# A change to a kernel

A Trainium2 kernel in raw Bass. Each change is traced through the code before it is run; then its result is given, and at the end why.

## The inputs

From the reference program:

~~~python
kernel_name = 'mk_perceiver_d2_seqx_r2_29f6d4'
~~~

The reference program's inputs, by name, type and shape:

~~~text
x: float32 [8, 64, 512]
ctx_1024: float32 [8, 1601, 512]
L0_xattn_W: float32 [512, 512]
L0_xattn_b: float32 [512]
L0_attn_time_decay: float32 [512]
L0_attn_time_first: float32 [512]
L0_attn_time_mix_k: float32 [512]
L0_attn_time_mix_v: float32 [512]
L0_attn_time_mix_r: float32 [512]
L0_attn_Wk: float32 [512, 512]
L0_attn_Wv: float32 [512, 512]
L0_attn_Wr: float32 [512, 512]
L0_attn_Wo: float32 [512, 512]
L0_ffn_controller: float32 [512, 16, 4]
L0_ffn_f1: float32 [512, 16, 4, 64]
L0_ffn_f2: float32 [16, 4, 64, 512]
L0_ffn_bias: float32 [16, 4, 64]
L1_xattn_Wq: float32 [512, 512]
L1_xattn_Wk: float32 [512, 512]
L1_xattn_Wv: float32 [512, 512]
L1_xattn_Wp: float32 [512, 512]
L1_xattn_bp: float32 [512]
L1_attn_Wq: float32 [512, 512]
L1_attn_Wk: float32 [512, 512]
L1_attn_Wv: float32 [512, 512]
L1_attn_Wo: float32 [512, 512]
L1_ffn_weight_q: int8 [512, 512]
L1_ffn_weight_scale: float32 [512]
L1_ffn_bias: float32 [512]
~~~

## The kernel

This version passes the check below. Parts that the changes do not touch are left out, as marked.

~~~python
from contextlib import ExitStack
import concourse.bass as bass
from concourse import mybir
ALU = mybir.AluOpType
ACT = mybir.ActivationFunctionType
AX = mybir.AxisListType
F32 = mybir.dt.float32
BF16 = mybir.dt.bfloat16
P = 128
B, T, D = 8, 64, 512
NC = D // P
NT = B * T // P
# ... lines 13 to 19 left out
NE, ES, ESZ = 16, 4, 64
E = NE * ES
EP = E // 2
G = B * T // NE
LN_EPS = 1e-5
# ... lines 25 to 34 left out
PIECE_TILE = (0, 4, 8, 10, KT_N)
# ... lines 36 to 44 left out
def projections():
    jobs = []
# ... lines 47 to 52 left out
def attention(jobs):
    jobs = list(jobs)
# ... lines 55 to 71 left out
def numbered(steps, first=0):
    jobs = [x for x in steps if x[0] not in "soh"]
# ... lines 74 to 78 left out
def at4(steps, b):
    if steps is FIRST4:
        return AT_FIRST4, 0
    return (AT_LAST4 if steps is LAST4 else AT_BATCH4), b * N_BATCH4 + N_FIRST4
def mid_jobs():
    jobs = []
# ... lines 85 to 100 stand in the diff
        add(f"sel{tt}", 4, "da")
# ... lines 102 to 112 stand in the diff
    add("y5", 4, "d")
    add("xqt", 4, "da")
    add("y6", 4, "d")
    return jobs
JOBS = mid_jobs()
JOB = {(name, i): n for n, (name, i, _) in enumerate(JOBS)}
MID = 4
def build(nc, x, ctx_, W0, vecs, Wk, Wv, Wr, Wo, ctrl, f1, f2, Wq4, Wk4, Wv4,
# ... lines 121 to 123 left out
    def natural(w):
        return w.rearrange("(ec p) d -> p ec d", p=P)
    with ExitStack() as es:
# ... lines 127 to 131 left out
        def sem(name):
            if name not in sems:
                sems[name] = es.enter_context(nc.semaphore(name))
            return sems[name]
# ... lines 136 to 138 left out
        R3 = sb("R3", [P, 4, NC, D])
        LT = sb("LT", [P, NC, B * T])
        Z = sb("Z", [P, 2, NC * D])
        X = sb("X", [P, NT, D])
        LN = sb("LN", [P, NT, D])
# ... lines 144 to 147 left out
        mv2 = sb("mv2", [P, NT, 2])
        var = sb("var", [P, NT])
        sd = sb("sd", [P, NT])
        rstd = sb("rstd", [P, NT])
# ... lines 152 to 158 left out
        ewk = sb("ewk", [P, 3 * NC])
# ... lines 160 to 167 left out
        def view(a, n, *dims):
            v = R[:, a:a + n]
            if len(dims) == 2:
                return v.rearrange("p (a b) -> p a b", b=dims[1])
            if len(dims) == 3:
                return v.rearrange("p (a b c) -> p a b c", b=dims[1], c=dims[2])
            return v
# ... lines 175 to 184 left out
        def inc(ins, name, by=1):
            return ins.then_inc(sem(name), by)
        def bank(name, i):
            return BK[JOB[name, i] % MID]
        def filled(name, i):
            j = JOB[name, i]
            return sem(f"mid_full{j % MID}"), j // MID + 1
        def readout(name, i):
            j = JOB[name, i]
            return sem(f"mid_read{j % MID}"), j // MID + 1
# ... lines 195 to 199 left out
        def transposes(pe, name, i, blocks):
            bk = open_bank(pe, name, i)
            for k, (src, rows, cols) in enumerate(blocks):
                last = pe.transpose(bk[0:cols, k * P:k * P + rows], src, ident[0:rows, 0:rows])
            last.then_inc(filled(name, i)[0], 1)
        def product(pe, name, i, lhs, rhs, n=512, rows=P):
            bk = open_bank(pe, name, i)
            for k in range(NC):
                last = pe.matmul(bk[0:rows, 0:n], lhs(k), rhs(k), start=k == 0, stop=k == NC - 1)
            last.then_inc(filled(name, i)[0], 1)
        def evacuate(eng, me, name, dst):
            for j, (n, i, who) in enumerate(JOBS):
                if n == name and who == me:
                    eng.wait_ge(*filled(name, i))
                    o, src = dst(i)
                    ins = eng.tensor_copy(o, src) if me == "d" else eng.copy(o, src)
                    ins.then_inc(readout(name, i)[0], 1)
        def all_read(pe, name, n):
            for i in range(n):
                pe.wait_ge(*readout(name, i))
        def b4(bk):
# ... lines 221 to 233 stand in the diff
        permx = Z[:, 0, 1280:1280 + 512].rearrange("p (a k) -> p a k", k=32)
# ... lines 235 to 242 stand in the diff
        keys = [view(u * batch4, KW, NC, MP) for u in range(2)]
        vals = [view(u * batch4 + KW, CTXW, KT_N, D) for u in range(2)]
        free4 = 2 * batch4
        low = [R[:, free4 + k * 2048:free4 + (k + 1) * 2048] for k in range(2)]
        wraw = R3[:, 0], R3[:, 2]
        low_r = [float32r(f"low{k}", free4 + k * 2048) for k in range(2)]
# ... lines 249 to 255 stand in the diff
        p4 = Z[:, 1, 0:M]
        on = Z[:, 1, M + 1:M + 1 + 256].rearrange("p (a n) -> p a n", n=HD)
        bprow = Z[:, 1, 0:D]
        lnw = LN.rearrange("p a d -> p (a d)")
# ... lines 260 to 277 left out
        xq = view(4096, 2048, NT, D)
        wsrow = R3[:, 3, 0]
        bqrow = R3[:, 3, 1]
        y6 = view(6144, 2048, NT, D)
        block = es.enter_context(nc.Block())
        w0n, w0t = R3[:, 0], Z[:, 0].rearrange("p (a b) -> p a b", b=D)
        ext = R3[:, 1]
        gt = LT
# ... lines 286 to 295 stand in the diff
            for u in range(2):
                for w in range(2):
                    load_context(cn[u][w], 2 * u + w, f"cn{u}{w}_in")
            sp.wait_ge(*filled("g", 3))
            sp.wait_ge(*filled("exb", 0))
            for w, wt in enumerate((Wk, Wv, Wr, Wo)):
                inc(sp.dma_start(bt[w], natural(wt)), f"b{w}_in", 16)
            with sp.Fori(1, B // 4) as i:
                for u in range(2):
                    sp.wait_ge(sem("pv1"), 2 * i - 1 + u)
                    for w in range(2):
                        load_context(cn[u][w], 4 * i + 2 * u + w, f"cn{u}{w}_in")
            def store():
                inc(sp.dma_start(out, X[:, :, :]), "stored", 16)
                sp.wait_ge(sem("stored"), 16)
            if upto == 1:
# ... lines 312 to 325 stand in the diff
                sp.wait_ge(sem("cw_in"), 32)
                sp.wait_ge(sem("f2_in"), 16)
                sp.wait_ge(*readout("y2", 3))
                return store()
            if upto == 3:
                sp.wait_ge(*readout("y3", 3))
                return store()
            sp.wait_ge(*filled("inner", 3))
            inc(sp.dma_start(wraw[0], natural(Wk4)), "wk4_in", 16)
            inc(sp.dma_start(wraw[1], natural(Wv4)), "wv4_in", 16)
            sp.wait_ge(*filled("inter", 15))
# ... lines 337 to 346 left out
            def load_batch(b):
                for c in range(KC):
                    if c >= 2:
                        projected(b, c - 2)
# ... lines 351 to 356 stand in the diff
                load_batch(b)
            sp.wait_ge(sem("pv4"), B - 1)
            inc(sp.dma_start(wp4, natural(Wp4)), "wp4_in", 16)
            for w, wt in enumerate((Wq5, Wk5, Wv5, Wo5)):
                inc(sp.dma_start(dt[w], natural(wt)), f"d{w}_in", 16)
            inc(sp.dma_start(wq32, natural(wq)), "wq_in", 16)
            if upto == 4:
                sp.wait_ge(sem("wq_in"), 16)
                for w in range(4):
                    sp.wait_ge(sem(f"d{w}_in"), 16)
                sp.wait_ge(*readout("y4", 3))
                return store()
            sp.wait_ge(*filled("y4", 3))
            inc(sp.dma_start(wsrow, ws.unsqueeze(0).to_broadcast([P, D])), "row_in", 16)
            inc(sp.dma_start(bqrow, bq.unsqueeze(0).to_broadcast([P, D])), "row_in", 16)
            if upto == 5:
                sp.wait_ge(sem("wq_in"), 16)
                sp.wait_ge(sem("row_in"), 32)
                sp.wait_ge(*readout("y5", 3))
# ... lines 376 to 381 left out
        def _(pool):
# ... lines 383 to 386 left out
            for i in range(4):
                pool.wait_ge(*readout("g", i))
            inc(pool.tensor_copy(GP[:, :, :], gt[:, :, 0:P]), "gp")
            with pool.Fori(1, NT) as p:
                pool.wait_ge(sem("s1"), 4 * p + 2)
# ... lines 392 to 397 stand in the diff
                                   base=0, pattern=[[-16, 8]], channel_multiplier=1), "gmask")
            pool.wait_ge(sem("gmask"), 2)
            inc(pool.affine_select(out=gmask[:, :], in_=gmask[:, :], compare_op=ALU.is_ge, fill=0.0,
# ... lines 401 to 403 left out
            def spread_queries(dst, src):
                for j in range(4):
                    rows = slice(32 * j, 32 * j + 32)
# ... lines 407 to 415 left out
            for i in range(4):
                pool.wait_ge(*readout("q4", i))
            pool.wait_ge(*filled("ln3", 3))
# ... lines 419 to 427 left out
            pool.wait_ge(sem("qb"), B)
            for i in range(4):
                pool.wait_ge(*readout("q5", i))
# ... lines 431 to 433 left out
            with pool.Fori(0, 2) as g:
                pool.wait_ge(sem("s5"), 4 * g + 4)
                for w in range(4):
# ... lines 437 to 465 stand in the diff
                    if JOBS[JOB[f"sel{tt}", c]][2] == me:
                        eng.wait_ge(*filled(f"sel{tt}", c))
                        copy(sel[:, c, :, tt * 8:(tt + 1) * 8],
                             bank(f"sel{tt}", c)[:, :].rearrange("p (e g) -> p e g", g=8)
                             ).then_inc(readout(f"sel{tt}", c)[0], 1)
        def inter_dst(n):
            q, c = n // 4, n % 4
            return (intert[:, c, :, 16 * q:16 * q + 16],
                    bank("inter", n)[:, :].rearrange("p (e g) -> p g e", g=G))
        def steps4(eng, run):
            run(FIRST4, None, None)
            run(BATCH4, 0, 0)
            with eng.Fori(0, B // 2 - 1) as i:
                for u in (1, 0):
                    run(BATCH4, 2 * i + 2 - u, u)
            run(LAST4, B - 1, 1)
# ... lines 482 to 488 stand in the diff
                product(pe, "ex", ec, lambda k: w0t[:, k, ec * P:(ec + 1) * P], lambda k: LT[:, k, :])
            for i in range(4):
                pe.wait_ge(*readout("ex", i))
            pe.wait_ge(sem("w0_in"), 16)
            for dc in range(NC):
                product(pe, "g", dc, lambda k: w0n[:, k, dc * P:(dc + 1) * P], lambda k: ext[:, k, :])
            pe.wait_ge(sem("v_in"), 16)
            bk = open_bank(pe, "exb", 0)
# ... lines 497 to 500 left out
            last.then_inc(filled("exb", 0)[0], 1)
            for i in range(4):
                pe.wait_ge(*readout("g", i))
            pe.wait_ge(*readout("exb", 0))
            inc(pe.nop(), "s1", 2)
            with pe.Fori(0, B // 4) as i:
                for u in range(2):
                    p = 2 * i + u
                    def ctx_transposes(c):
                        for t in chunk_tiles(c):
                            n = tile_keys(t)
                            for w in range(2):
                                if c == 0 and t == 0:
                                    pe.wait_ge(sem(f"cn{u}{w}_in"), 32 * i + 32)
# ... lines 515 to 555 left out
                    inc(last, "pv1")
            if upto == 1:
                return
# ... lines 559 to 577 stand in the diff
            for k in range(NC):
                last = pe.matmul(bk[0:E, :], CW[:, k, :], LT[:, k, :], start=k == 0, stop=k == NC - 1)
            last.then_inc(filled("logit", 0)[0], 1)
            pe.wait_ge(sem("permt"), 1)
            transposes(pe, "permt", 0, [(permt[:, tt * P:(tt + 1) * P], E, P) for tt in range(NT)])
            for tt in range(NT):
                pe.wait_ge(sem("permb"), tt + 1)
                for c in range(NC):
                    bk = open_bank(pe, f"sel{tt}", c)
                    pe.matmul(bk[:, :], LN[:, tt, c * P:(c + 1) * P], permb[:, tt, :, :], start=True,
                              stop=True).then_inc(filled(f"sel{tt}", c)[0], 1)
            for tt in range(NT):
                all_read(pe, f"sel{tt}", NC)
            for q in range(4):
                pe.wait_ge(sem(f"f1_in{q}"), 16)
# ... lines 593 to 601 stand in the diff
                pe.wait_ge(*readout("inner", q))
# ... lines 603 to 617 stand in the diff
                for i in range(4):
# ... lines 619 to 627 stand in the diff
                product(pe, "q4", ec, lambda k: wq4[:, k, ec * P:(ec + 1) * P], lambda k: LT[:, k, :])
            for i in range(4):
                pe.wait_ge(*readout("q4", i))
# ... lines 631 to 641 left out
            def run4(steps, b, u):
# ... lines 643 to 650 left out
                for kind, x in steps:
                    job = kind, x
                    if kind == "k":
                        c, ec = x
# ... lines 655 to 657 left out
                        bk = bank4(job)
                        last = three_products(bk[:, 0:n], 0, slice(ec * P, (ec + 1) * P), c, slice(0, n), True)
                        done4(job, last)
                    elif kind == "v":
                        n, c = min(P, MP - x * P), piece_of(x)
                        bk, first = bank4(job), (x - PIECE_TILE[c]) * P
# ... lines 664 to 674 left out
                    elif kind == "pt":
                        pr, g = x
                        pe.wait_ge(sem("e4"), 32 * b + 4 * pr + g + 5)
                        bk = bank4(job)
# ... lines 679 to 683 left out
                    elif kind == "o":
                        if x == 0:
                            pe.wait_ge(sem("on4"), 2 * b + 2)
                        for t in range(KT_N):
# ... lines 688 to 691 left out
                            for r in range(2):
                                rows = slice(r * T, (r + 1) * T)
# ... lines 694 to 697 left out
                    elif kind == "ot":
# ... lines 699 to 701 left out
                                                on[:, 4 * x:4 * x + 4, :].rearrange("p a c -> p (a c)"), ident[:, :]))
            steps4(pe, run4)
            pe.wait_ge(sem("wp4_in"), 16)
# ... lines 705 to 715 stand in the diff
            for w, name in enumerate(("q5", "k5")):
                for ec in range(NC):
                    product(pe, name, ec, lambda k: dt[w][:, k, ec * P:(ec + 1) * P], lambda k: LT[:, k, :])
            for b in range(B):
                product(pe, "v5", b, lambda k: LT[:, k, b * T:(b + 1) * T], lambda k: dt[2][:, k, :], rows=T)
# ... lines 721 to 750 left out
            for i in range(2):
                pe.wait_ge(sem(f"pt5_read{i}"), B // 2 + 1)
            pe.wait_ge(sem("ot5_read"), B + 1)
# ... lines 754 to 761 left out
            for tt in range(NT):
                pe.wait_ge(*readout("xqt", tt))
# ... lines 764 to 772 stand in the diff
                dve.tensor_scalar(ext[:, i, :], bank("ex", i)[:, :], col["b0"][:, i:i + 1], None,
                                  ALU.add).then_inc(readout("ex", i)[0], 1)
            evacuate(dve, "d", "g", lambda i: (gt[:, i, :], bank("g", i)[:, :]))
            evacuate(dve, "d", "exb", lambda i: (exb[:, :], bank("exb", 0)[:, 0:NT]))
# ... lines 777 to 779 left out
            with dve.Fori(0, B // 4) as i:
                for u in range(2):
# ... lines 782 to 801 left out
                    for g in (0, 2):
                        dve.wait_ge(sem("pt1_full0"), 2 * p + g // 2 + 1)
                        last = dve.tensor_copy(pt1[:, 4 * g:4 * g + 4, :], b4(BK[2]))
                        inc(last, "pt1_read0")
                    dve.wait_ge(sem("e1"), p + 2)
                    inc(dve.reciprocal(rinv[:, 0:1], rs[:, 0:1]), "ri1")
                    dve.wait_ge(sem("ri1"), p + 1)
                    dve.wait_ge(sem("pv1"), p + 1)
                    xp = X[:, bass.ds(p, 1), :].rearrange("p a d -> p (a d)")
                    inc(dve.scalar_tensor_tensor(out=xp, in0=SC[:, 1536:2048], scalar=rinv[:, 0:1], in1=xp,
# ... lines 812 to 829 stand in the diff
                for c in range(NC):
# ... lines 831 to 870 stand in the diff
                              ALU.add).then_inc(readout("logit", 0)[0], 1)
            dve.wait_ge(*readout("logit", 0))
            lg = logit.rearrange("p (g t) -> p g t", t=NE)
            inc(dve.tensor_reduce(gmx[:, :], lg, AX.X, ALU.max), "gmx")
            dve.wait_ge(sem("gmx"), 1)
            inc(dve.tensor_tensor(permt.rearrange("p (g t) -> p g t", t=NE), lg,
                                  gmx[:, :].unsqueeze(2).to_broadcast([E, G, NE]), ALU.is_equal), "permt")
# ... lines 878 to 883 left out
            dve.wait_ge(*readout("permt", 0))
# ... lines 885 to 889 left out
            dve.wait_ge(*filled("sel3", 3))
            inc(dve.memset(inner, 0.0), "inner0")
            dve.wait_ge(sem("inner0"), 1)
            for q in range(4):
                dve.wait_ge(*filled("inner", q))
                pairs = bank("inner", q)[:, :].rearrange("p (j g) -> p j g", g=64)
                for r in range(2):
                    rows = slice(64 * r, 64 * r + 64)
                    dst = inner[rows, 8 * q:8 * q + 8, 32 * r:32 * r + 32]
                    inc(dve.tensor_tensor(dst, pairs[rows, :, 32 * r:32 * r + 32],
                                          fbias[rows, 8 * q:8 * q + 8].unsqueeze(2).to_broadcast([64, 8, G]),
                                          ALU.add), "inner_b")
                dve.wait_ge(sem("inner_b"), 2 * q + 2)
                dst = inner[:, 8 * q:8 * q + 8, :]
# ... lines 904 to 918 stand in the diff
            evacuate(dve, "d", "q4", lambda i: (qt[:, i, :], bank("q4", i)[:, :]))
            for n in range(RING4):
                inc(dve.nop(), f"read4_{n}", 1 + (n < SKIP4))
            inc(dve.nop(), "on4", 2)
            def run4(steps, b, u):
                at, before = at4(steps, b)
                nxt, nu = (0, 0) if steps is FIRST4 else (b + 1, 1 - u)
                def copied(x, dst, src):
# ... lines 927 to 934 left out
                for kind, x in steps:
                    if kind == "k":
                        c, ec = x
# ... lines 938 to 951 left out
                    elif kind == "o" and x == HP - 1:
# ... lines 953 to 958 left out
                        for r in range(2):
                            rows = slice(64 * r, 64 * r + 64)
                            inc(dve.tensor_tensor(on[rows, :, :], BK[3][rows, :].rearrange("p (a n) -> p a n", n=64)
                                                  [:, :, 32 * r:32 * r + 32],
                                                  rinv[rows, :].unsqueeze(2).to_broadcast([64, HP, HD]), ALU.mult), "on4")
                    elif kind == "ot":
                        copied((kind, x), ot[:, 2 * x:2 * x + 2, bass.ds(b * T, T)],
# ... lines 966 to 977 stand in the diff
            dve.wait_ge(sem("causal"), 3)
            with dve.Fori(0, 2) as g:
# ... lines 980 to 997 left out
                for w in range(4):
                    dve.wait_ge(sem("ri5"), 4 * g + w + 1)
                    dve.wait_ge(sem("pv5"), 4 * g + w + 1)
                    for r in range(2):
                        rows = slice(64 * r, 64 * r + 64)
                        inc(dve.tensor_tensor(on5[rows, w, :].rearrange("p (a n) -> p a n", n=HD),
                                              SC[rows, w * 512:(w + 1) * 512].rearrange("p (a n) -> p a n", n=64)
# ... lines 1005 to 1018 stand in the diff
                inc(dve.tensor_reduce(mx[:, tt:tt + 1], LN[:, tt, :], AX.X, ALU.max, apply_absolute_value=True), "amax")
            dve.wait_ge(sem("amax"), 4)
            inc(dve.tensor_scalar(mx[:, 4:8], mx[:, 0:4], Q_EPS, 1.0 / 127.0, ALU.max, ALU.mult), "xs")
            dve.wait_ge(sem("xs"), 1)
            inc(dve.reciprocal(nb[:, 0:4], mx[:, 4:8]), "xs")
# ... lines 1024 to 1034 left out
            evacuate(dve, "d", "xqt", lambda tt: (xqt[:, :, tt * P:(tt + 1) * P], b4(bank("xqt", tt))))
            for tt in range(NT):
                dve.wait_ge(*filled("y6", tt))
                dve.scalar_tensor_tensor(out=y6[:, tt, :], in0=bank("y6", tt)[:, :], scalar=mx[:, 4 + tt:5 + tt],
                                         in1=wsrow, op0=ALU.mult, op1=ALU.mult).then_inc(readout("y6", tt)[0], 1)
                dve.wait_ge(*readout("y6", tt))
                dve.wait_ge(sem("xbq"), tt + 1)
# ... lines 1042 to 1049 stand in the diff
                act.activation(ext[:, i, :], bank("ex", i)[:, :], ACT.Identity,
                               bias=col["b0"][:, i:i + 1]).then_inc(readout("ex", i)[0], 1)
            evacuate(act, "a", "g", lambda i: (gt[:, i, :], bank("g", i)[:, :]))
# ... lines 1053 to 1055 left out
            with act.Fori(0, B // 4) as i:
                for u in range(2):
# ... lines 1058 to 1069 left out
                    act.wait_ge(sem("pt1_full1"), 2 * p + 1)
                    inc(act.copy(pt1[:, 4:8, :], b4(BK[3])), "pt1_read1")
                    act.wait_ge(sem("pt1_full1"), 2 * p + 2)
# ... lines 1073 to 1084 stand in the diff
            for w in range(3):
                for c in range(NC):
# ... lines 1087 to 1120 stand in the diff
                at, before = at4(steps, b)
                nxt = 0 if steps is FIRST4 else b + 1
                def split_high(c):
                    n = NC * piece_n(c, 1)
                    act.wait_ge(sem(f"chunk_in{c % 2}"), 16 * (KC // 2 * nxt + c // 2 + 1))
                    inc(act.copy(high_r[c % 2][:, 0:n], low[c % 2][:, 0:n]), "high")
# ... lines 1127 to 1132 left out
                for kind, x in steps:
# ... lines 1134 to 1137 left out
                    elif kind == "pt":
# ... lines 1139 to 1142 left out
                        last = act.copy(pt4[g][:, 0:full, :], b4(BK[n])[:, 0:full, :])
                        if g == KC - 1:
                            last = act.copy(pt4[g][0:MR, full, :], BK[n][0:MR, full * P:(full + 1) * P])
                        inc(last, f"read4_{n}")
# ... lines 1147 to 1156 stand in the diff
            inc(act.nop(), "pt5_read0")
            inc(act.nop(), "pt5_read1")
            inc(act.nop(), "ot5_read")
            with act.Fori(0, 2) as g:
# ... lines 1161 to 1163 left out
                for w in range(4):
                    act.wait_ge(sem(f"pt5_full{w % 2}"), 2 * g + w // 2 + 1)
                    pairs = pt5[0:T, w, :, :].rearrange("p (a r) n -> p a r n", r=2)
                    for r in range(2):
                        last = act.copy(pairs[:, :, r, :], b4(BK[1 + w % 2])[r * T:(r + 1) * T, :, :])
                    inc(last, f"pt5_read{w % 2}")
                for w in range(4):
                    act.wait_ge(sem("ot5_full"), 4 * g + w + 1)
                    inc(act.copy(ot[:, :, bass.ds((4 * g + w) * T, T)],
# ... lines 1173 to 1179 stand in the diff
            "L0_attn_time_mix_r", "L0_ffn_bias"]
def laid_out(inputs):
    import numpy as np
    ctx = inputs["ctx_1024"]
    padded = np.concatenate([ctx, np.zeros((B, M % 2, D), ctx.dtype)], axis=1)
    pieces = [padded[:, PIECE_TILE[c] * P:][:, :piece_n(c, 1)] for c in range(KC)]
    ctx_t = np.concatenate([c.reshape(B, -1, NC, P).transpose(0, 3, 2, 1).reshape(B, P, -1) for c in pieces], axis=2)
# ... lines 1187 to 1204 left out
def kernel(**inputs):
# ... lines 1206 to 1210 left out
    for name, a in laid_out({name: np.asarray(a) for name, a in inputs.items()}).items():
        arrays[f"in_{name}"] = a
        args.append(nc.dram_tensor(f"in_{name}", a.shape, mybir.dt.from_np(a.dtype), kind="ExternalInput").ap())
    args.append(nc.dram_tensor("out_0", (B, T, D), F32, kind="ExternalOutput").ap())
# ... lines 1215 to 1217 left out
~~~

## The check

Each version is built for the chip and then run in the instruction-level simulator with its race detector on. The run must end, and the outputs must be finite and agree with the reference within bounds. A version can fail by a data race, a semaphore race, a deadlock, NaN or inf, wrong values, a read of memory that it has not written, or a refusal by the build. The simulator fills memory that was never written with NaN and refuses most reads of bytes that still belong to an earlier tile.

## Change 1, to the kernel above

~~~diff
--- before.py
+++ after.py
@@ -85,16 +85,21 @@
     def add(name, n, engines):
         for i in range(n):
             jobs.append((name, i, engines[i % len(engines)]))
-    add("ln0", 4, "da")
+    def add_normed(name, s):
+        for tt in range(NT):
+            jobs.append((name, tt, "d"))
+            if tt:
+                jobs.append((f"ln{s}", tt - 1, "a"))
+        jobs.append((f"ln{s}", NT - 1, "a"))
+    add("ln0", 4, "a")
     add("ex", 4, "da")
     add("g", 4, "da")
     add("exb", 1, "d")
-    add("ln1", 4, "da")
-    add("k", 4, "a")
-    add("v", 4, "d")
+    add("ln1", 4, "a")
+    for c in range(NC):
+        jobs += [("k", c, "a"), ("v", c, "d")]
     add("r", 4, "a")
-    add("y2", 4, "d")
-    add("ln2", 4, "da")
+    add_normed("y2", 2)
     add("logit", 1, "d")
     add("permt", 1, "a")
     for tt in range(4):
@@ -102,11 +107,9 @@
     add("inner", 4, "d")
     add("inter", 16, "da")
     add("intert", 16, "da")
-    add("y3", 4, "d")
-    add("ln3", 4, "da")
+    add_normed("y3", 3)
     add("q4", 4, "da")
-    add("y4", 4, "d")
-    add("ln4", 4, "da")
+    add_normed("y4", 4)
     add("q5", 4, "da")
     add("k5", 4, "da")
     add("v5", 8, "a")
@@ -221,13 +224,15 @@
             return bk[:, :].rearrange("p (a b) -> p a b", b=P)
         mixed = [view(8192 + k * 2048, 2048, NC, D) for k in range(3)]
         ek = view(8192 + 3 * 2048, 2048, NC, D)
-        ekv, sr, num, den = R3[:, 0], R3[:, 1], LN, LT
+        ekv, sr, num, den = view(0, 2048, NC, D), view(2048, 2048, NC, D), LN, LT
         sa, sbb = (Z[:, k].rearrange("p (c t) -> p c t", t=B * T) for k in (0, 1))
         rwkv = mixed[0]
+        decay = view(4096, 2048, NC, B * T)
+        kept = view(6144, 512)
         def steps(v):
             return v.rearrange("p c (b t) -> p (c b) t", t=T)
-        f1s = [view(q * 4096, 4096, NC, 1024) for q in range(4)]
-        f2s = view(16384, 16384, EP, D)
+        f1s = [view(16384 + q * 4096, 4096, NC, 1024) for q in range(4)]
+        f2s = view(0, 16384, EP, D)
         logit = Z[0:E, 0, 0:512]
         permt = Z[0:E, 0, 512:1024]
         permn = Z[:, 0, 1024:1024 + NT * E].rearrange("p (a e) -> p a e", e=E)
@@ -235,8 +240,8 @@
         permb = Z[:, 1, :].rearrange("p (a e g) -> p a e g", a=NT, g=8)
         inner = Z[:, 1, :].rearrange("p (a k) -> p a k", k=2 * G)
         sel = R3.rearrange("p a c n -> p (a c n)").rearrange("p (c e g) -> p c e g", c=NC, g=G)
-        intert = view(0, 8192, NC, G, E)
-        intern = view(8192, 8192, G // 2, D)
+        intert = view(24576, 8192, NC, G, E)
+        intern = view(16384, 8192, G // 2, D)
         MP = M + 1
         KW = NC * MP
         batch4 = KW + CTXW
@@ -249,7 +254,7 @@
         high_r = [float32r("high0", free4 + 4096), float32r("high1", LT_AT)]
         wlow = [float32r(f"wlow{w}", R3_AT + 2 * w * 2048).rearrange("p (c n) -> p c n", n=D) for w in range(2)]
         whigh = [float32r(f"whigh{w}", R3_AT + (2 * w + 1) * 2048).rearrange("p (c n) -> p c n", n=D) for w in range(2)]
-        wq4 = view(batch4 + KW, 2048, NC, D)
+        wq4 = view(14336, 2048, NC, D)
         wp4 = view(8704, 2048, NC, D)
         qt = Z[:, 0].rearrange("p (c t) -> p c t", t=B * T)
         ot = qt
@@ -286,10 +291,11 @@
         bt = [R3[:, w] for w in range(4)]
         @block.sync
         def _(sp):
-            inc(sp.dma_start(X[:, :, :], x), "x_in", 16)
-            inc(sp.dma_start(w0n, natural(W0)), "w0_in", 16)
+            for tt in range(NT):
+                inc(sp.dma_start(X[:, tt, :], x[:, tt, :]), f"x{tt}_in", 16)
             inc(sp.dma_start(w0t, natural(W0t)), "w0t_in", 16)
             inc(sp.dma_start(vcols[:, :], vecs), "v_in", 16)
+            inc(sp.dma_start(w0n, natural(W0)), "w0_in", 16)
             def load_context(dst, b, name):
                 inc(sp.dma_start(dst[:, 0:MF, :], ctx_[b, 0:MF * P, :].rearrange("(p t) d -> p t d", t=MF)), name, 16)
                 inc(sp.dma_start(dst[0:MR, MF, :], ctx_[b, MF * P:M, :]), name, 16)
@@ -312,14 +318,13 @@
                 sp.wait_ge(sem("o1_read"), NT + 1)
                 return store()
             sp.wait_ge(sem("pv1"), NT)
-            inc(sp.dma_start(f2s, f2.rearrange("e s f d -> (e s f) d").rearrange("(q p) d -> p q d", p=P)), "f2_in", 16)
             inc(sp.dma_start(CW[:, :, :], ctrl.rearrange("d e s -> d (e s)").rearrange("(c p) n -> p c n", p=P)), "cw_in", 16)
             inc(sp.dma_start(tiecol[:, :], tie), "cw_in", 16)
             f1v = f1.rearrange("d e s f -> d (e s f)").rearrange("(c p) n -> p c n", p=P)
             for q in range(4):
-                if q == 2:
-                    sp.wait_ge(*filled("y2", 3))
                 inc(sp.dma_start(f1s[q], f1v[:, :, q * 1024:(q + 1) * 1024]), f"f1_in{q}", 16)
+            sp.wait_ge(*filled("y2", 3))
+            inc(sp.dma_start(f2s, f2.rearrange("e s f d -> (e s f) d").rearrange("(q p) d -> p q d", p=P)), "f2_in", 16)
             if upto == 2:
                 for q in range(4):
                     sp.wait_ge(sem(f"f1_in{q}"), 16)
@@ -351,6 +356,7 @@
                     elif not (isinstance(b, int) and b == 0):
                         projected(b - 1, c + 2)
                     load_chunk(b, c)
+            sp.wait_ge(*filled("intert", 15))
             load_batch(0)
             load_batch(1)
             with sp.Fori(2, B) as b:
@@ -392,6 +398,10 @@
                 inc(pool.tensor_copy(GP[:, :, :], gt[:, :, bass.ds(p * P, P)]), "gp")
             if upto == 1:
                 return
+            pool.wait_ge(sem("pv1"), NT)
+            inc(pool.memset(kept, 1.0), "kept")
+            pool.wait_ge(sem("kept"), 1)
+            inc(pool.memset(kept.rearrange("p (b t) -> p b t", t=T)[:, :, 0:1], 0.0), "kept")
             inc(pool.memset(gmask[:, :], 1.0), "gmask")
             pool.wait_ge(sem("gmask"), 1)
             inc(pool.affine_select(out=gmask[:, :], in_=gmask[:, :], compare_op=ALU.is_ge, fill=0.0,
@@ -437,29 +447,48 @@
                     last = spread_queries(lambda rows, j: q5v[rows, w, :, j // 2, (j % 2) * T:(j % 2 + 1) * T],
                                           lambda rows: qt[rows, :, bass.ds((4 * g + w) * T, T)])
                 inc(last, "qb5")
-        def ln_stats(dve, s):
-            for tt in range(NT):
+        def norm(dve, s, first=None, slow=False):
+            def statistics(tt):
+                if first:
+                    first(tt)
                 inc(dve.bn_stats(stats[:, tt, :], X[:, tt, :]), "ln_stats")
-            dve.wait_ge(sem("ln_stats"), 4 * s + 4)
-            for tt in range(NT):
+                dve.wait_ge(sem("ln_stats"), NT * s + tt + 1)
                 inc(dve.bn_aggr(mv2[:, tt, :], stats[:, tt, :]), "ln_mv")
-            dve.wait_ge(sem("ln_mv"), 4 * s + 4)
-            inc(dve.tensor_scalar(var[:, :], mv2[:, :, 1], LN_EPS, None, ALU.add), "ln_var")
-            dve.wait_ge(sem("ln_sd"), s + 1)
-            inc(dve.reciprocal(rstd[:, :], sd[:, :]), "ln_rstd")
-            dve.wait_ge(sem("ln_rstd"), s + 1)
-            for tt in range(NT):
+                dve.wait_ge(sem("ln_mv"), NT * s + tt + 1)
+                inc(dve.tensor_scalar(var[:, tt:tt + 1], mv2[:, tt, 1:2], LN_EPS, None, ALU.add), "ln_var")
+            def rows(tt):
+                dve.wait_ge(sem("ln_sd"), NT * s + tt + 1)
+                inc(dve.reciprocal(rstd[:, tt:tt + 1], sd[:, tt:tt + 1]), "ln_rstd")
+                dve.wait_ge(sem("ln_rstd"), NT * s + tt + 1)
                 inc(dve.tensor_scalar(LN[:, tt, :], X[:, tt, :], mv2[:, tt, 0:1], rstd[:, tt:tt + 1],
                                       ALU.subtract, ALU.mult), "ln_rows")
-        def ln_sqrt(act, s):
-            act.wait_ge(sem("ln_var"), s + 1)
-            inc(act.activation(sd[:, :], var[:, :], ACT.Sqrt), "ln_sd")
-        def ln_transposes(pe, s):
-            for tt in range(NT):
-                pe.wait_ge(sem("ln_rows"), 4 * s + tt + 1)
-                transposes(pe, f"ln{s}", tt, [(LN[:, tt, c * P:(c + 1) * P], P, P) for c in range(NC)])
-        def ln_out(eng, me, s):
-            evacuate(eng, me, f"ln{s}", lambda tt: (LT[:, :, tt * P:(tt + 1) * P], b4(bank(f"ln{s}", tt))))
+            late = 0 if slow else 1
+            for tt in range(NT + late):
+                if tt < NT:
+                    statistics(tt)
+                if tt >= late:
+                    rows(tt - late)
+        def norm_sqrt(act, s, tt):
+            act.wait_ge(sem("ln_var"), NT * s + tt + 1)
+            inc(act.activation(sd[:, tt:tt + 1], var[:, tt:tt + 1], ACT.Sqrt), "ln_sd")
+        def norm_act(act, s):
+            for tt in range(NT + 1):
+                if tt < NT:
+                    norm_sqrt(act, s, tt)
+                if tt:
+                    norm_out(act, s, tt - 1)
+        def norm_out(act, s, tt):
+            act.wait_ge(*filled(f"ln{s}", tt))
+            act.copy(LT[:, :, tt * P:(tt + 1) * P], b4(bank(f"ln{s}", tt))).then_inc(readout(f"ln{s}", tt)[0], 1)
+        def norm_transposes(pe, s, tt):
+            pe.wait_ge(sem("ln_rows"), NT * s + tt + 1)
+            transposes(pe, f"ln{s}", tt, [(LN[:, tt, c * P:(c + 1) * P], P, P) for c in range(NC)])
+        def normed(pe, s, y):
+            for tt in range(NT + 1):
+                if tt < NT:
+                    y(tt)
+                if tt:
+                    norm_transposes(pe, s, tt - 1)
         def sel_out(eng, me, copy):
             for tt in range(NT):
                 for c in range(NC):
@@ -482,7 +511,8 @@
         @block.tensor
         def _(pe):
             pe.wait_ge(sem("ident"), 1)
-            ln_transposes(pe, 0)
+            for tt in range(NT):
+                norm_transposes(pe, 0, tt)
             all_read(pe, "ln0", 4)
             pe.wait_ge(sem("w0t_in"), 16)
             for ec in range(NC):
@@ -559,19 +589,24 @@
             for k in (0, 1):
                 pe.wait_ge(sem(f"t1_read{k}"), NT * KT_N + 1)
                 pe.wait_ge(sem(f"pt1_read{k}"), 2 * NT + 1)
-            ln_transposes(pe, 1)
-            for w, name in enumerate("kvr"):
-                pe.wait_ge(sem(f"b{w}_in"), 16)
-                pe.wait_ge(sem(f"mixed{w}"), NC)
-                for ec in range(NC):
+            for tt in range(NT):
+                norm_transposes(pe, 1, tt)
+            for ec in range(NC):
+                for w, name in enumerate("kv"):
+                    if ec == 0:
+                        pe.wait_ge(sem(f"b{w}_in"), 16)
+                        pe.wait_ge(sem(f"mixed{w}"), NC)
                     product(pe, name, ec, lambda k: bt[w][:, k, ec * P:(ec + 1) * P], lambda k: mixed[w][:, k, :])
+            pe.wait_ge(sem("b2_in"), 16)
+            pe.wait_ge(sem("mixed2"), NC)
+            for ec in range(NC):
+                product(pe, "r", ec, lambda k: bt[2][:, k, ec * P:(ec + 1) * P], lambda k: mixed[2][:, k, :])
             pe.wait_ge(sem("b3_in"), 16)
             pe.wait_ge(sem("rwkv"), NC)
-            for tt in range(NT):
-                product(pe, "y2", tt, lambda k: rwkv[:, k, tt * P:(tt + 1) * P], lambda k: bt[3][:, k, :])
+            normed(pe, 2, lambda tt: product(pe, "y2", tt, lambda k: rwkv[:, k, tt * P:(tt + 1) * P],
+                                             lambda k: bt[3][:, k, :]))
             if upto == 2:
                 return
-            ln_transposes(pe, 2)
             all_read(pe, "ln2", 4)
             pe.wait_ge(sem("cw_in"), 32)
             bk = open_bank(pe, "logit", 0)
@@ -593,9 +628,11 @@
                 bk = open_bank(pe, "inner", q)
                 for j in range(8):
                     for k in range(NC):
-                        last = pe.matmul(bk[:, j * 64:(j + 1) * 64], f1s[q][:, k, j * P:(j + 1) * P],
-                                         sel[:, k, 2 * (8 * q + j):2 * (8 * q + j) + 2, :],
-                                         start=k == 0, stop=k == NC - 1)
+                        for r in range(2):
+                            last = pe.matmul(bk[64 * r:64 * r + 64, j * 64:(j + 1) * 64],
+                                             f1s[q][:, k, j * P + 64 * r:j * P + 64 * r + 64],
+                                             sel[:, k, 2 * (8 * q + j):2 * (8 * q + j) + 2, :],
+                                             start=k == 0, stop=k == NC - 1)
                 last.then_inc(filled("inner", q)[0], 1)
             pe.wait_ge(sem("f2_in"), 16)
             for q in range(4):
@@ -603,15 +640,17 @@
                 for c in range(NC):
                     bk = open_bank(pe, "inter", 4 * q + c)
                     for j in range(8):
-                        last = pe.matmul(bk[:, j * 64:(j + 1) * 64], f2s[:, 8 * q + j, c * P:(c + 1) * P],
-                                         inner[:, 8 * q + j, :], start=True, stop=True)
+                        for r in range(2):
+                            last = pe.matmul(bk[64 * r:64 * r + 64, j * 64:(j + 1) * 64],
+                                             f2s[:, 8 * q + j, c * P + 64 * r:c * P + 64 * r + 64],
+                                             inner[:, 8 * q + j, :], start=True, stop=True)
                     last.then_inc(filled("inter", 4 * q + c)[0], 1)
             all_read(pe, "inter", 16)
             for gp in range(G // 2):
                 transposes(pe, "intert", gp, [(intert[:, c, 2 * gp:2 * gp + 2, :].rearrange("p g e -> p (g e)"), P, P)
                                               for c in range(NC)])
             pe.wait_ge(sem("permx"), 2)
-            for tt in range(NT):
+            def combination(tt):
                 for i in range(4):
                     pe.wait_ge(*readout("intert", 4 * tt + i))
                 bk = open_bank(pe, "y3", tt)
@@ -619,9 +658,9 @@
                     last = pe.matmul(bk[i * 32:(i + 1) * 32, :], permx[:, 4 * tt + i, :], intern[:, 4 * tt + i, :],
                                      start=True, stop=True)
                 last.then_inc(filled("y3", tt)[0], 1)
+            normed(pe, 3, combination)
             if upto == 3:
                 return
-            ln_transposes(pe, 3)
             all_read(pe, "ln3", 4)
             pe.wait_ge(sem("wq4_in"), 16)
             for ec in range(NC):
@@ -705,11 +744,10 @@
             jobs_done = (N_FIRST4 + (B - 1) * N_BATCH4) * RING4 + len(AT_LAST4)
             for n in range(RING4):
                 pe.wait_ge(sem(f"read4_{n}"), (jobs_done - n + RING4 - 1) // RING4 + 1)
-            for tt in range(NT):
-                product(pe, "y4", tt, lambda k: ot[:, k, tt * P:(tt + 1) * P], lambda k: wp4[:, k, :])
+            normed(pe, 4, lambda tt: product(pe, "y4", tt, lambda k: ot[:, k, tt * P:(tt + 1) * P],
+                                             lambda k: wp4[:, k, :]))
             if upto == 4:
                 return
-            ln_transposes(pe, 4)
             all_read(pe, "ln4", 4)
             for w in range(4):
                 pe.wait_ge(sem(f"d{w}_in"), 16)
@@ -764,9 +802,7 @@
                 product(pe, "y6", tt, lambda k: xqt[:, k, tt * P:(tt + 1) * P], lambda k: wqt[:, k, :])
         @block.vector
         def _(dve):
-            dve.wait_ge(sem("x_in"), 16)
-            ln_stats(dve, 0)
-            ln_out(dve, "d", 0)
+            norm(dve, 0, lambda tt: dve.wait_ge(sem(f"x{tt}_in"), 16))
             dve.wait_ge(sem("v_in"), 16)
             for i in (0, 2):
                 dve.wait_ge(*filled("ex", i))
@@ -812,18 +848,19 @@
                                                  op0=ALU.mult, op1=ALU.add), "o1_read")
             if upto == 1:
                 return
-            def add_rows(name):
-                for tt in range(NT):
+            def add_row(name):
+                def add(tt):
                     dve.wait_ge(*filled(name, tt))
                     dve.tensor_tensor(X[:, tt, :], X[:, tt, :], bank(name, tt)[:, :],
                                       ALU.add).then_inc(readout(name, tt)[0], 1)
+                    dve.wait_ge(*readout(name, tt))
+                return add
             inc(dve.tensor_scalar(mix1[:, :], vcols[:, 12:24], -1.0, 1.0, ALU.mult, ALU.add), "mix1")
             dve.wait_ge(sem("o1_read"), NT + 1)
-            ln_stats(dve, 1)
+            norm(dve, 1)
             for w in range(3):
                 inc(dve.memset(steps(mixed[w])[:, :, 0:1], 0.0), "first0")
-            ln_out(dve, "d", 1)
-            for tt in (1, 3):
+            for tt in range(NT):
                 dve.wait_ge(*readout("ln1", tt))
             dve.wait_ge(sem("first0"), 3)
             for w, name in enumerate(("mk", "mv", "mr")):
@@ -831,40 +868,31 @@
                     dve.wait_ge(sem(f"before{w}"), c + 1)
                     inc(dve.scalar_tensor_tensor(out=mixed[w][:, c, :], in0=LT[:, c, :], scalar=col[name][:, c:c + 1],
                                                  in1=mixed[w][:, c, :], op0=ALU.mult, op1=ALU.add), f"mixed{w}")
+            dve.wait_ge(sem("decay"), NC)
             for c in range(NC):
                 dve.wait_ge(*readout("k", c))
+                inc(dve.tensor_tensor_scan(sbb[:, c, :], decay[:, c, :], ek[:, c, :], 0.0, ALU.mult, ALU.add), "scan")
                 dve.wait_ge(*filled("v", c))
                 dve.tensor_tensor(ekv[:, c, :], ek[:, c, :], bank("v", c)[:, :], ALU.mult).then_inc(readout("v", c)[0], 1)
-            for c in range(NC):
                 dve.wait_ge(*readout("v", c))
-            dve.wait_ge(sem("ew"), 2)
-            with dve.Fori(0, B) as b:
-                for c in range(NC):
-                    for src, dst in ((ekv, sa), (ek, sbb)):
-                        last = dve.tensor_tensor_scan(dst[:, c, bass.ds(b * T, T)],
-                                                      ewk[:, c:c + 1].to_broadcast([P, T]),
-                                                      src[:, c, bass.ds(b * T, T)], 0.0, ALU.mult, ALU.add)
-                inc(last, "scan")
-            dve.wait_ge(sem("scan"), B)
-            for c in range(NC):
-                for dst, src in ((num, sa), (den, sbb)):
-                    dve.wait_ge(sem("own"), 2 * NC)
+                inc(dve.tensor_tensor_scan(sa[:, c, :], decay[:, c, :], ekv[:, c, :], 0.0, ALU.mult, ALU.add), "scan")
+                for dst, src in ((den, sbb), (num, sa)):
+                    dve.wait_ge(sem("own"), 2 * c + 1 + (dst is num))
+                    dve.wait_ge(sem("scan"), 2 * c + 1 + (dst is num))
                     v = dst[:, c, :].rearrange("p (b t) -> p b t", t=T)[:, :, 1:T]
                     s_ = src[:, c, :].rearrange("p (b t) -> p b t", t=T)[:, :, 0:T - 1]
                     inc(dve.tensor_tensor(v, v, s_, ALU.add), "nd")
                 dve.wait_ge(sem("nd"), 2 * c + 2)
                 inc(dve.reciprocal(den[:, c, :], den[:, c, :]), "rden")
+                dve.wait_ge(sem("rden"), c + 1)
+                inc(dve.tensor_tensor(num[:, c, :], num[:, c, :], den[:, c, :], ALU.mult), "wkv")
+            for c in range(NC):
+                dve.wait_ge(sem("wkv"), c + 1)
                 dve.wait_ge(*readout("r", c))
-                inc(dve.tensor_tensor(num[:, c, :], num[:, c, :], sr[:, c, :], ALU.mult), "nsr")
-                dve.wait_ge(sem("rden"), c + 1)
-                dve.wait_ge(sem("nsr"), c + 1)
-                inc(dve.tensor_tensor(rwkv[:, c, :], num[:, c, :], den[:, c, :], ALU.mult), "rwkv")
-            add_rows("y2")
+                inc(dve.tensor_tensor(rwkv[:, c, :], num[:, c, :], sr[:, c, :], ALU.mult), "rwkv")
+            norm(dve, 2, add_row("y2"), slow=True)
             if upto == 2:
                 return
-            dve.wait_ge(*readout("y2", 3))
-            ln_stats(dve, 2)
-            ln_out(dve, "d", 2)
             dve.wait_ge(sem("cw_in"), 32)
             dve.wait_ge(*filled("logit", 0))
             dve.tensor_scalar(logit, bank("logit", 0)[0:E, :], tiecol[:, 0:1], None,
@@ -904,15 +932,12 @@
                 dve.tensor_scalar(dst, dst, 0.0, None, ALU.max).then_inc(readout("inner", q)[0], 1)
             evacuate(dve, "d", "inter", inter_dst)
             evacuate(dve, "d", "intert", lambda gp: (intern[:, gp, :], bank("intert", gp)[:, :]))
-            add_rows("y3")
+            norm(dve, 3, add_row("y3"))
             if upto == 3:
                 return
             for w in range(2):
                 dve.wait_ge(sem("whigh"), w + 1)
                 inc(dve.tensor_tensor(wlow[w], wraw[w], whigh[w].bitcast(F32), ALU.subtract), "split")
-            dve.wait_ge(*readout("y3", 3))
-            ln_stats(dve, 3)
-            ln_out(dve, "d", 3)
             dve.wait_ge(sem("bp_in"), 16)
             for tt in range(NT):
                 inc(dve.tensor_tensor(X[:, tt, :], X[:, tt, :], bprow, ALU.add), "xbp")
@@ -966,12 +991,9 @@
                                lambda bk: bk[:, 0:P].rearrange("p (r q) -> p r q", q=T))
             steps4(dve, run4)
             dve.wait_ge(sem("xbp"), 4)
-            add_rows("y4")
+            norm(dve, 4, add_row("y4"), slow=True)
             if upto == 4:
                 return
-            dve.wait_ge(*readout("y4", 3))
-            ln_stats(dve, 4)
-            ln_out(dve, "d", 4)
             evacuate(dve, "d", "q5", lambda i: (qt[:, i, :], bank("q5", i)[:, :]))
             evacuate(dve, "d", "k5", lambda i: (k5[:, i, :], bank("k5", i)[:, :]))
             inc(dve.nop(), "on5", 8)
@@ -1005,14 +1027,12 @@
                                               [:, :, 32 * r:32 * r + 32],
                                               rs[rows, w * 8:w * 8 + 8].unsqueeze(2).to_broadcast([64, HP, HD]),
                                               ALU.mult), "on5")
-            add_rows("y5")
+            norm(dve, 5, add_row("y5"), slow=True)
             if upto == 5:
                 return
             dve.wait_ge(sem("wq_in"), 16)
             dve.wait_ge(*filled("y5", 3))
             inc(dve.tensor_copy(wqt, wq8), "wqt")
-            dve.wait_ge(*readout("y5", 3))
-            ln_stats(dve, 5)
             dve.wait_ge(sem("ln_rows"), 24)
             dve.wait_ge(sem("row_in"), 32)
             for tt in range(NT):
@@ -1042,8 +1062,7 @@
                 inc(dve.tensor_tensor(X[:, tt, :], X[:, tt, :], y6[:, tt, :], ALU.add), "out")
         @block.scalar
         def _(act):
-            ln_sqrt(act, 0)
-            ln_out(act, "a", 0)
+            norm_act(act, 0)
             act.wait_ge(sem("v_in"), 16)
             for i in (1, 3):
                 act.wait_ge(*filled("ex", i))
@@ -1073,12 +1092,11 @@
                     inc(act.copy(pt1[0:MR, 12, :], BK[3][0:MR, 0:P]), "pt1_read1")
             if upto == 1:
                 return
-            ln_sqrt(act, 1)
             inc(act.activation(ewk[:, 8:12], col["td"], ACT.Exp), "etd")
             act.wait_ge(sem("etd"), 1)
             inc(act.activation(ewk[:, 0:4], ewk[:, 8:12], ACT.Exp, scale=-1.0), "ew")
             inc(act.activation(ewk[:, 4:8], col["tf"], ACT.Exp), "ew")
-            ln_out(act, "a", 1)
+            norm_act(act, 1)
             act.wait_ge(sem("mix1"), 1)
             act.wait_ge(sem("ew"), 2)
             all_read(act, "ln1", 4)
@@ -1087,34 +1105,34 @@
                     inc(act.activation(mixed[w][:, c, :].rearrange("p (b t) -> p b t", t=T)[:, :, 1:T],
                                        LT[:, c, :].rearrange("p (b t) -> p b t", t=T)[:, :, 0:T - 1],
                                        ACT.Copy, scale=mix1[:, 4 * w + c:4 * w + c + 1]), f"before{w}")
+            act.wait_ge(sem("kept"), 2)
+            for c in range(NC):
+                inc(act.activation(decay[:, c, :], kept, ACT.Copy, scale=ewk[:, c:c + 1]), "decay")
             for c in range(NC):
                 act.wait_ge(*filled("k", c))
                 act.activation(ek[:, c, :], bank("k", c)[:, :], ACT.Exp).then_inc(readout("k", c)[0], 1)
-            act.wait_ge(sem("mixed2"), NC)
-            for c in range(NC):
                 act.wait_ge(*readout("k", c))
+                if c == 0:
+                    act.wait_ge(sem("mixed2"), NC)
                 inc(act.activation(den[:, c, :], ek[:, c, :], ACT.Copy, scale=ewk[:, 4 + c:5 + c]), "own")
-            for c in range(NC):
                 act.wait_ge(*readout("v", c))
                 inc(act.activation(num[:, c, :], ekv[:, c, :], ACT.Copy, scale=ewk[:, 4 + c:5 + c]), "own")
             for c in range(NC):
                 act.wait_ge(*filled("r", c))
                 act.activation(sr[:, c, :], bank("r", c)[:, :], ACT.Sigmoid).then_inc(readout("r", c)[0], 1)
+            norm_act(act, 2)
             if upto == 2:
                 return
-            ln_sqrt(act, 2)
-            ln_out(act, "a", 2)
             evacuate(act, "a", "permt", lambda i: (permn, b4(bank("permt", 0))[:, :, 0:E]))
             sel_out(act, "a", act.copy)
             evacuate(act, "a", "inter", inter_dst)
             evacuate(act, "a", "intert", lambda gp: (intern[:, gp, :], bank("intert", gp)[:, :]))
+            norm_act(act, 3)
             if upto == 3:
                 return
             for w, name in enumerate(("wk4_in", "wv4_in")):
                 act.wait_ge(sem(name), 16)
                 inc(act.copy(whigh[w], wraw[w]), "whigh")
-            ln_sqrt(act, 3)
-            ln_out(act, "a", 3)
             evacuate(act, "a", "q4", lambda i: (qt[:, i, :], bank("q4", i)[:, :]))
             inc(act.nop(), "e4", 4)
             def run4(steps, b, u):
@@ -1147,10 +1165,9 @@
                         if g == KC - 1 and pr + 1 < HP:
                             exponentials(pr + 1)
             steps4(act, run4)
+            norm_act(act, 4)
             if upto == 4:
                 return
-            ln_sqrt(act, 4)
-            ln_out(act, "a", 4)
             evacuate(act, "a", "q5", lambda i: (qt[:, i, :], bank("q5", i)[:, :]))
             evacuate(act, "a", "k5", lambda i: (k5[:, i, :], bank("k5", i)[:, :]))
             evacuate(act, "a", "v5", lambda b: (v5[0:T, b, :], bank("v5", b)[0:T, :]))
@@ -1173,7 +1190,8 @@
                                  BK[3][:, 0:256].rearrange("p (k q) -> p k q", q=T)), "ot5_read")
             if upto == 5:
                 return
-            ln_sqrt(act, 5)
+            for tt in range(NT):
+                norm_sqrt(act, 5, tt)
             evacuate(act, "a", "xqt", lambda tt: (xqt[:, :, tt * P:(tt + 1) * P], b4(bank("xqt", tt))))
 _OUTS = [((B, T, D), "float32")]
 _VECTORS = ["L0_xattn_b", "L0_attn_time_decay", "L0_attn_time_first", "L0_attn_time_mix_k", "L0_attn_time_mix_v",
~~~

### Trace

1. Hunks in order.
   - `mid_jobs`: ln0 to ln4 are evacuated by "a" only. k and v jobs alternate. y2/ln2, y3/ln3 and y4/ln4 interleave through `add_normed`.
   - Views: `ekv` R 0-2048, `sr` 2048-4096, `decay` 4096-6144, `kept` 6144-6656, `f1s` 16384-32768, `f2s` 0-16384, `intert` 24576-32768, `intern` 16384-24576, `wq4` 14336-16384.
   - sync: x comes in four DMAs with `x{tt}_in`, f1 is ungated after `pv1`, f2 follows `filled("y2", 3)`, and `load_batch(0)` follows `filled("intert", 15)`.
   - pool: two memsets of `kept`.
   - LayerNorm: per-tile `norm`, `norm_sqrt`, `norm_act`, `norm_transposes`, `normed`.
   - PE: k/v alternation, and inner and inter split into 64-column halves.
   - DVE: one scan over 512 columns, `wkv`, `add_row`, norms moved. ACT: `decay`, fused k/own loop, norms moved.

2. Job numbers. ln0 is 0-3, ex 4-7, g 8-11, exb 12, ln1 13-16. k(c)=17+2c and v(c)=18+2c end at 24, r is 25-28. The y2/ln2 group is y0=29, y1=30, ln0=31, y2=32, ln1=33, y3=34, ln2=35, ln3=36. `normed` issues y(0); y(1), ln(0); y(2), ln(1); y(3), ln(2); ln(3), the same order. Group sizes are unchanged (8 and 8), so every later job outside the interleaved groups keeps its bank. PE's `for ec: for w` gives k0,v0,k1,v1, which matches too.

3. Does a fast norm (s=3) deadlock? DVE runs stats0, stats1, rows0, stats2, rows1, stats3, rows2, rows3. ACT runs sqrt0, sqrt1, out0, sqrt2, out1, and so on. PE needs rows0 for ln(0), then issues y(2). stats2 needs y(2), but rows0 comes before it on DVE and needs only sqrt0. out0 precedes sqrt2 on ACT and needs only ln(0). ln(1) reuses the bank of y(0), already read by stats0; ln(2) reuses that of ln(0). No cycle. In the slow form rows(tt) follows stats(tt) and needs sqrt(tt); PE has y(tt+1) out before ln(tt). It runs through.

4. Counts. `ln_stats`, `ln_mv`, `ln_var`, `ln_sd`, `ln_rstd` and `ln_rows` each rise by 4 per norm, each from one engine. For s=5, tt=3 the wait is 24, and the surviving `dve.wait_ge(sem("ln_rows"), 24)` agrees. ACT issues four `norm_sqrt(act, 5, tt)`. For s=0 each `first(tt)` waits for its own `x{tt}_in` at 16, one DMA per semaphore.

5. Same-engine hazards in `norm`. bn_stats reads the X that `add` wrote; `dve.wait_ge(*readout(name, tt))` stands between. bn_aggr waits `ln_stats`, the var op waits `ln_mv`, rows waits `ln_rstd`. After norm 3, `xbp` writes X, which rows(3) reads, and the old `ln_out` wait is gone. DVE first waits `whigh`, incremented by ACT after `norm_act(act, 3)`, whose norm_out(3) waits for PE transposes behind `ln_rows` 16. That closes it by a semaphore chain.

6. Who may still use R 0-8192 when `kept`, `decay`, `ekv` and `sr` are written? The old f1 pieces 0 and 1 were loaded to exactly 0-8192 after `sem("pv1"), NT`; pool now waits for the same value. DVE waits `pv1` for the last batch, and ACT's decay follows `kept` 2. The second memset waits `kept` 1. Likewise, f1 at 16384-32768 takes the place of f2, gated then and now by `pv1` at NT.

7. Is the single scan right? `kept` is 1 except 0 at t=0 of each 64 columns; `decay` = kept × ewk[c]. The state becomes 0·state + ek at each batch start, then ew·state + ek, equal to the eight separate scans. Only columns 1 to T-1 add the previous state, as before. DVE's dropped `ew` wait is covered by ACT waiting for `ew` 2 before `decay`, and DVE waiting for `decay` NC.

8. Fused loop. ACT increments `own` for den(c) to 2c+1 and for num(c) to 2c+2. DVE increments `scan` for sbb to 2c+1 and for sa to 2c+2. DVE's pair loop is den first, waiting 2c+1, then num with 2c+2. c=0: 1, 2; c=2: 5, 6; c=3: 7, 8. `nd` 2c+2 then reciprocal, `rden` c+1, product `wkv`; then num × sr waits `wkv` and `readout("r", c)`. The product is only reassociated.
   Can it lock? ACT at c waits readout v(c); DVE supplies it after readout k(c), which ACT gave first. `mixed2` at c==0 is complete before DVE reaches this loop. PE's k(2)=21 needs k(0)=17 read, r(3)=28 needs v(3)=24 read; both arrive. den overwrites LT only after `mixed2`, num overwrites LN only after `all_read(act, "ln1", 4)`.

9. Does rwkv overwrite `mixed[0]` while PE reads it? Its write waits for readout r(c), which follows filled r(c). All k products precede r on PE, and the Trainium skill's TensorE page says matmuls complete in program order. Closed.

10. f2 into 0-16384 after filled y2(3). PE there has waited `rwkv` NC, so DVE's reads of ekv, sr, decay and ek are behind it, and ACT's reads of kept, ek and ekv are behind `decay` and `own`. PE's reads of mixed and rwkv are done. Closed. `ekv` and `sr` leave R3, so bt[0] and bt[1] are no longer overwritten at all.

11. Early norm writes against remaining y products. LN rows and LT columns are written while y(1..3) run. y2 reads R and R3 (`rwkv`, `bt[3]`); y3 reads `permx` in Z and `intern` in R; y4 reads `ot` in Z and `wp4` in R. None reads LN or LT. For norm 5 the y5 operands are left out; `dt` is loaded after `pv4` B-1 with no wait on norm 4, so it cannot lie in LN if norm 4 passes values correctly.

12. Split matmuls. inner: for each k, r=0 and r=1 both start at k=0 on partitions 0-63 and 64-127 of one bank. The PSUM page makes the zero region bank × quadrants written, so r=1 clears quadrants 2 and 3 only and r=0's sums survive k=1 to 3. The next j clears bits, not data. Output starts of 0 and 64 are legal column tiles, and different column tiles may share a bank. The columns `j * P + 64 * r` land on partition 64r, the same mapping. inter is single-shot and also matches.

13. `intert` at 24576 overwrites f1s[2] and f1s[3]: inter is evacuated only after filled inter(0), behind all inner matmuls. `intern` over f1s[0] and f1s[1] is later still. Do the context chunks hit them? `low` begins at free4 = 2·(KW+CTXW). With 12 full tiles plus a remainder, M ≥ 1537, so KW ≥ 6152; CTXW = 13·512 = 6656; free4 ≥ 25616. That is above `intern` (ends 24576) but inside `intert`. The new `sp.wait_ge(*filled("intert", 15))` is behind PE's last read of `intert`. Nothing before that fill needs a chunk, so no cycle.

14. `wq4` at 14336-16384 lies under f2s rows 28-31, read by inter q=3. Its DMA is in left-out lines; the printed wait right before them is `filled("inter", 15)`. It lies past vals[0] (ends ≥ 12808, and free4 + 6144 must fit 32768, so at most 13312) and inside keys[1], which is filled only from PE work after q4.

15. Weighing. No fault was met. The riskiest new access is the chunk load over `intert`, closed by the wait on filled intert(15); next is f2 over the RWKV buffers, closed by filled y2(3). What remains is unseen lines that might name `x_in` or rely on old placements. Forecast: the version passes.

Verdict before the run: it passes the check (chance of passing: 83 in 100).

### Result

The version passed the check.

## Why change 1 passed

A near version failed with a data race:

~~~text
RaceCondition: Single-core race (core 0)
WRITE(R3) without proper synchronization with prior op READ(R3) which is PE instruction #789, but this WRITE is only synchronized with PE instructions through #788.
Prior Instruction I-1104 :  PE Matmult wait:S[mid_read3]>=4 out=[dt.float32@B7_set:[[512, 128], [1, 512]]] in=[dt.float32@R_set+8192:[[32768, 128], [1, 512]], dt.float32@R3_set+128:[[8192, 128], [1, 128]]] start_tensor_calc=True stop_tensor_calc=False tile_size=(128, 128) tile_position=(0, 0) 
[cut]
~~~

From that version to this one (the hunks that bear on the fault; 3 others are left out):

~~~diff
--- before.py
+++ after.py
@@ -225,5 +225,5 @@
         mixed = [view(8192 + k * 2048, 2048, NC, D) for k in range(3)]
         ek = view(8192 + 3 * 2048, 2048, NC, D)
-        ekv, sr, num, den = R3[:, 0], R3[:, 1], LN, LT
+        ekv, sr, num, den = view(0, 2048, NC, D), view(2048, 2048, NC, D), LN, LT
         sa, sbb = (Z[:, k].rearrange("p (c t) -> p c t", t=B * T) for k in (0, 1))
         rwkv = mixed[0]
@@ -232,6 +232,6 @@
         def steps(v):
             return v.rearrange("p c (b t) -> p (c b) t", t=T)
-        f1s = [view(q * 4096, 4096, NC, 1024) for q in range(4)]
-        f2s = view(16384, 16384, EP, D)
+        f1s = [view(16384 + q * 4096, 4096, NC, 1024) for q in range(4)]
+        f2s = view(0, 16384, EP, D)
         logit = Z[0:E, 0, 0:512]
         permt = Z[0:E, 0, 512:1024]
@@ -319,12 +319,11 @@
                 return store()
             sp.wait_ge(sem("pv1"), NT)
-            inc(sp.dma_start(f2s, f2.rearrange("e s f d -> (e s f) d").rearrange("(q p) d -> p q d", p=P)), "f2_in", 16)
             inc(sp.dma_start(CW[:, :, :], ctrl.rearrange("d e s -> d (e s)").rearrange("(c p) n -> p c n", p=P)), "cw_in", 16)
             inc(sp.dma_start(tiecol[:, :], tie), "cw_in", 16)
             f1v = f1.rearrange("d e s f -> d (e s f)").rearrange("(c p) n -> p c n", p=P)
             for q in range(4):
-                if q == 1:
-                    sp.wait_ge(*filled("y2", 3))
                 inc(sp.dma_start(f1s[q], f1v[:, :, q * 1024:(q + 1) * 1024]), f"f1_in{q}", 16)
+            sp.wait_ge(*filled("y2", 3))
+            inc(sp.dma_start(f2s, f2.rearrange("e s f d -> (e s f) d").rearrange("(q p) d -> p q d", p=P)), "f2_in", 16)
             if upto == 2:
                 for q in range(4):
~~~

The easiest place to break is the interleaved k/v loop. PE now issues `k` product 1 right after `v` product 0, and it still reads `bt[0]`, which is `R3[:, 0]`. DVE writes `ekv[:, c, :]` after only `dve.wait_ge(*filled("v", c))`, which covers PE up to the last matmul of v(c).

The near version had `ekv` at `R3[:, 0]`. Its message shows exactly this. The prior read has stationary operand `R3_set+128` (`bt[0]`, k=0, ec=1), moving operand `R_set+8192` (`mixed[0]`), bank `B7`, and `wait:S[mid_read3]>=4`. That is job 19, k(1): 19 % 4 = 3, and the bank's previous job is 15. The write, likely that of `ekv[:, 0, :]`, is ordered only through #788, one instruction earlier.

The deciding rule comes from the message: a write needs a wait that covers another engine's prior read.

Here `ekv ... = view(0, 2048, NC, D)` keeps the write out of R3. That space in R is free because `f1s` now starts at 16384, and `f2s`, which covers 0 to 16384, is loaded only after `sp.wait_ge(*filled("y2", 3))`. PE reaches y2 only after `rwkv` is complete, so the reads of `ekv` are over. In the passing kernel before the change, `ekv` also lay in R3, but all k products preceded all v products, so `filled("v", 0)` covered every read of `bt[0]`.

On a chip. No chip run of this version is shown, and a pass in the simulator leaves that open.

The trace in hindsight. The forecast was right. Steps 6 and 10 carry the deciding part: the new placement in R is free before and after its use. The main reason for the move was missed. No step asks what `ekv` in R3 would do once k(1) follows v(0), and step 15 ranks other accesses as riskiest.

Step 10 is false in "no longer overwritten at all": `sel` is a view of all of R3 and is written later, and `wraw` is loaded into `R3[:, 0]` and `R3[:, 2]`. Only the early overwrites by `ekv` and `sr` are gone.

Steps 13 and 14 rest partly on left-out sizes and DMA lines, and step 11 on the unseen y5 operands. The pass settles those doubts for the simulator only.

To carry over. When two product series are interleaved on PE, recheck every buffer that reuses a weight's space: the wait that once covered all reads of that weight may now cover only the first product.
